# A change to a kernel

A Trainium2 kernel in raw Bass. Each change is traced through the code before it is run; then its result is given, and at the end why.

## The inputs

From the reference program:

~~~python
kernel_name = 'mk_xattn_seq_d2_seqx_r4_65af5c'
~~~

The reference program's inputs, by name, type and shape:

~~~text
x: float32 [4, 1024, 256]
ctx_1024: float32 [4, 154, 256]
L0_xattn_Wq1: float32 [256, 256]
L0_xattn_Wkv1: float32 [256, 512]
L0_xattn_Wo1: float32 [256, 256]
L0_xattn_bo1: float32 [256]
L0_xattn_Wq2: float32 [256, 256]
L0_xattn_Wkv2: float32 [256, 512]
L0_xattn_Wo2: float32 [256, 256]
L0_xattn_bo2: float32 [256]
L0_xattn_Wff1: float32 [256, 2048]
L0_xattn_bff1: float32 [2048]
L0_xattn_Wff2: float32 [1024, 256]
L0_xattn_bff2: float32 [256]
L0_xattn_ln1_s: float32 [256]
L0_xattn_ln1_b: float32 [256]
L0_xattn_ln2_s: float32 [256]
L0_xattn_ln2_b: float32 [256]
L0_xattn_ln3_s: float32 [256]
L0_xattn_ln3_b: float32 [256]
L1_xattn_Wq: float32 [256, 256]
L1_xattn_bq: float32 [256]
L1_xattn_Wk: float32 [256, 256]
L1_xattn_bk: float32 [256]
L1_xattn_Wv: float32 [256, 256]
L1_xattn_bv: float32 [256]
~~~

## The kernel

This version passes the check below. Parts that the changes do not touch are left out, as marked.

~~~python
from contextlib import ExitStack
import concourse.bass as bass
from concourse import mybir
F32 = mybir.dt.float32
BF16 = mybir.dt.bfloat16
F32R = mybir.dt.float32r
ALU = mybir.AluOpType
ACT = mybir.ActivationFunctionType
AX_X = mybir.AxisListType.X
P = 128
B, S, D = 4, 1024, 256
H, DH = 16, 16
KD = D // P
CTX = 154
CT = CTX // 2
NCT = B * 2
CH = 256
TT = CH // P
NCH = B * S // CH
G = 4
W = P // G
VW = DH + 1
HG = H // G
CPB = S // CH
NU = NCH * HG
KT = S // P
SLOTS = HG * KT
PAIRS = G * TT
FF = 4 * D
FM = FF // P
PR2 = 5
PR = 4
EPS = 1e-5
SCALE = 64 ** -0.5
GELU_A = 1.702
PART_AT = ((0, 1, 2), (2, 1, 0))
STACK = ((0, 1, 0), (1, 2, 2))
ROWS = 6 * DH
SHIFT = 2
MAX_LAG, ATT_LAG, MID_LAG, CROSS_LAG, LAST_LAG = 4, 5, 6, 7, 8
NIT = NCH + LAST_LAG
PRE_STEPS, MID_STEPS, CROSS_STEPS, LAST_STEPS = 8, 9, 36, 26
PRE_AT, CROSS_AT, LAST_AT = (1, 5, 22), (0, 0, 24), (1, 1, 32)
CROSS_LOAD, DEN_LOAD, DEN_INV, LAST_LOAD = 26, 25, 27, 29
SUB = 3
PV_PLACE, LAST_PLACE = 1, 1
LEAD = 2
MAX_LAST, MAX_PAIRED, MAX_TURN = 18, 19, 21
O_STORE, UNIT_LOAD = 0, 2
CT_STEPS = 3
K2_STEP = CT_STEPS + 2
M_STEP = K2_STEP + 8
V2_STEP = M_STEP + 6
V2_STORE = V2_STEP + NCT
FF1_STEP = V2_STORE + 2
FF1_PIECES = 4
SETUP_STEPS = FF1_STEP + KD * FF1_PIECES
SETUP_AT = ([i for i in range(M_STEP)] + [SLOTS // 2 + 2 * i for i in range(6)]
            + [SLOTS + 2 + 3 * i for i in range(NCT + 1)]
            + [2 * SLOTS - 2] + [2 * SLOTS + 2 + 3 * i for i in range(KD * FF1_PIECES)])
def setup_steps(n, slot):
    return SETUP_AT.count(SLOTS * (n - MAX_LAG) + slot)
def stages(n):
    return (n < NCH, MAX_LAG <= n < NCH + ATT_LAG) + tuple(
        0 <= n - lag < NCH for lag in (ATT_LAG, MID_LAG, CROSS_LAG, LAST_LAG))
def share(total, slot, at):
    if slot < at[0] or total == 0:
        return 0
    return 1 + min(total - 1, max(0, -(-(total - 1) * (slot + 1 - at[1]) // (at[2] - at[1]))))
def max_tiles(place):
    return min(2 * PAIRS, -(-(place + 1) * 2 * PAIRS // (MAX_LAST + 1)))
def max_unit(n, at):
    unit = HG * (n - ATT_LAG) + at // (SUB * KT) + LEAD
    return (unit if 0 <= unit < NU else None), at % (SUB * KT)
def xattn_kernel(nc, t, out):
    ctx = ExitStack()
    with ctx:
        def sb(name, shape, dt=F32):
            return ctx.enter_context(nc.sbuf_tensor(name, shape, dt))
        def ps(name, shape):
            return ctx.enter_context(nc.psum_tensor(name, shape, F32))
        def sem(name):
            return ctx.enter_context(nc.semaphore(name))
        parts_s = nc.dram_tensor("parts_s", (2, B * P * 3, KD, S), BF16).ap()
        v_s = nc.dram_tensor("v_s", (B * S, H * VW), F32).ap()
        o1_s = nc.dram_tensor("o1_s", (NCH * H * W, CH), F32).ap()
        q2_s = nc.dram_tensor("q2_s", (NCH * P * 3, KD, CH), BF16).ap()
        o2_s = nc.dram_tensor("o2_s", (NCH * H * W, CH), F32).ap()
        k2_s = nc.dram_tensor("k2_s", (P * 3, B, KD * CTX), BF16).ap()
        v2_s = nc.dram_tensor("v2_s", (B * CTX, H * VW), F32).ap()
        m_s = nc.dram_tensor("m_s", (D + 1, B * CTX), F32).ap()
        vp_s = nc.dram_tensor("vp_s", (B * CTX, D), F32).ap()
        ident = sb("ident", [P, P])
        neghalf = sb("neghalf", [P, TT])
        wq1 = sb("wq1", [P, KD, D])
        wkv1 = sb("wkv1", [P, KD, 2 * D])
        wo1 = sb("wo1", [P, KD, D])
        wq2 = sb("wq2", [P, KD, D])
        wo2 = sb("wo2", [P, KD, D])
        with nc.sbuf_tensor("early", [P, 2, KD * 2 * FF], F32) as early_full:
            early = [early_full[:, i, :] for i in range(2)]
        wff1 = [sb(f"wff1_{part}", [P, KD, 2 * FF], F32R) for part in ("hi", "lo")]
        y3 = [sb(f"y3_{part}", [P, KD, CH], F32R) for part in ("hi", "lo")]
        wff2 = sb("wff2", [P, FM, D])
        bo1 = sb("bo1", [P, D])
        bo2 = sb("bo2", [P, D])
        bff2 = sb("bff2", [P, D])
        cols = sb("cols", [P, 2 * FM + 8 * KD])
        bff1 = cols[:, 0:2 * FM]
        ln_s, ln_b = [cols[:, 2 * FM + 3 * KD * i:2 * FM + 3 * KD * (i + 1)].rearrange(
            "p (l k) -> p l k", l=3) for i in range(2)]
        bql, bkl = [cols[:, 2 * FM + KD * i:2 * FM + KD * (i + 1)] for i in (6, 7)]
        b_tanh = sb("b_tanh", [P, FM])
        b_half = sb("b_half", [P, FM])
        ones = sb("ones", [1, P])
        qst = sb("qst", [ROWS + SHIFT, H, CH], BF16)
        kst = sb("kst", [ROWS + SHIFT, H, S], BF16)
        vg = sb("vg", [P, HG, KT, G * VW])
        probs = sb("probs", [P, PR, G, CH])
        o_sb = sb("o_sb", [P, 2, CH])
        mxh = sb("mxh", [P, PAIRS, 2])
        mxq = sb("mxq", [P, PAIRS])
        sh_hi = sb("sh_hi", [PAIRS, P], BF16)
        sh_lo = sb("sh_lo", [PAIRS, P], BF16)
        pre_x = sb("pre_x", [P, TT, D])
        pre_st = sb("pre_st", [P, TT, 6])
# ... lines 127 to 144 left out
        q2st_full = sb("q2st", [P, H, CH], BF16)
        q2st = q2st_full[0:ROWS + SHIFT, :, :]
        k2st = sb("k2st", [ROWS + SHIFT, H, CTX], BF16)
        v2_full = sb("v2", [P, 2, H * VW])
        v2 = v2_full[0:CT, :, :]
# ... lines 150 to 196 left out
        def ff1_piece(part, i):
            k, n = divmod(i, FF1_PIECES)
            cols_ = slice(n * 2 * FF // FF1_PIECES, (n + 1) * 2 * FF // FF1_PIECES)
            return part[:, k, cols_], ff1_raw[k][:, cols_]
        ps_max = [ps(f"ps_max{i}", [P, 512]) for i in range(2)]
        ps_s = [ps(f"ps_s{i}", [P, 512]) for i in range(2)]
        ps_o = ps("ps_o", [P, 512])
# ... lines 204 to 262 left out
        g_mx = sem("att_max")
        g_mp = sem("att_max_of_pairs")
        g_mT = sem("att_max_turned")
        g_shi = sem("att_shift_hi")
        g_slo = sem("att_shift_lo")
        g_shl = sem("att_shift_loaded")
# ... lines 269 to 271 left out
        g_o = sem("att_o_copied")
# ... lines 273 to 330 left out
        def q2_heads(f):
            h0 = 3 * (f % Q2F)
            return f // Q2F, h0, min(3, H - h0)
        def run(body, iterations):
            for n in iterations:
                body(n, n % 2, stages(n), stages(n - 1)[2], stages(n + 1))
        def walk(n, flags, setup, pre, mid, cross, last, att_work, max_work, tail, loads=lambda slot: None,
                 late_last=False):
            has_pre, has_max, has_att, has_mid, has_cross, has_last = flags
            def pre_mid():
                work = mid(n - MID_LAG, has_pre) if has_mid else iter(())
                for _ in range(3 * has_mid):
                    next(work)
                    yield
                if has_pre:
                    yield from pre(n)
                yield from work
# ... lines 348 to 351 left out
            ]
            def advance(i, slot, place=0, places=1):
                work, total, at = chains[i]
                at = [x * places for x in at]
                now = slot * places + place
                for _ in range(share(total, now - 1, at), share(total, now, at)):
                    next(work)
# ... lines 359 to 378 left out
        def _(sp):
            def wt(w):
                return w.rearrange("(k p) n -> p k n", p=P)
            def row(v):
                return v.partition_broadcast(P)
            def load_x(p, dst, done):
                sp.dma_start(dst[:, :, :], t["x"].rearrange("b s d -> (b s) d").rearrange(
                    "(c i p) d -> c p i d", i=TT, p=P)[p]).then_inc(done, 16)
            def load_weight(dst, name, done):
                sp.dma_start(dst, wt(t[name])).then_inc(done, 16)
            def load_bias(dst, name):
                sp.dma_start(dst, row(t[name])).then_inc(s_load3, 16)
            def store_parts(p, kind, tile):
                b, c = divmod(p, CPB)
                sp.dma_start(parts_s[kind].rearrange("(b p t) k (c s) -> b c p (t k) s", b=B, p=P, s=CH)[b, c],
                             tile[:, :, :].rearrange("p t (k s) -> p (t k) s", k=KD)).then_inc(a_qkst, 16)
            def store_v(p):
                sp.dma_start(v_s.rearrange("(c i p) n -> c p i n", i=TT, p=P)[p],
                             v_sb[:, :, :, :].rearrange("p i h w -> p i (h w)")).then_inc(a_vst, 16)
# ... lines 398 to 470 left out
            def load_stack(unit):
# ... lines 472 to 475 left out
                if c:
                    sp.wait_ge(g_s, (unit - HG + 1) * 2 * KT)
                if c % CPB == 0:
                    sp.dma_start(kst[0:3 * DH, heads, :], parts_s[1].rearrange(
                        "(b a j x) k s -> b a k x j s", b=B, a=2, j=G)[b, a, k]).then_inc(g_stack[g], 16)
                    for i, part in enumerate(STACK[1]):
                        sp.dma_start(kst[(3 + i) * DH:(4 + i) * DH, heads, :], parts_s[1].rearrange(
                            "(b a j d t) k s -> b a k t d j s", b=B, a=2, j=G, t=3)[b, a, k, part]
                                     ).then_inc(g_stack[g], 16)
                sp.dma_start(qst[0:3 * DH, heads, :], parts_s[0].rearrange(
                    "(b a j x) k (c s) -> b a k c x j s", b=B, a=2, j=G, s=CH)[b, a, k, c % CPB]).then_inc(g_stack[g], 16)
                for i, part in enumerate(STACK[0]):
                    sp.dma_start(qst[(3 + i) * DH:(4 + i) * DH, heads, :], parts_s[0].rearrange(
                        "(b a j d t) k (c s) -> b a k t c d j s", b=B, a=2, j=G, t=3, s=CH)[b, a, k, part, c % CPB]
                                 ).then_inc(g_stack[g], 16)
            def load_values(b, g):
                sp.wait_ge(a_vst, (b + 1) * CPB * 16)
                if b:
                    sp.wait_ge(g_av, (HG * (CPB * b - 1) + g + 1) * KT)
                sp.dma_start(vg[:, g, :, :], v_s.rearrange("(b k p) (g n) -> b g p k n", b=B, p=P, g=HG)[b, g]
                             ).then_inc(g_v[g], 16)
            def packed(which, rows):
                return (rows.rearrange("(r w) (c s) -> r c w s", w=W, c=P // H)[:, :, DH, :],
                        den_c[which][:, :])
            def load_den(which, rows):
                dram, tile = packed(which, rows)
                sp.dma_start(tile, dram).then_inc(c_den[which], 16)
            def store_inv(which, rows):
                dram, tile = packed(which, rows)
                sp.dma_start(dram, tile).then_inc(c_inv[which], 16)
            def load_sums(dst, rows, done):
                for k in range(KD):
                    sp.dma_start(dst[:, k, :], rows.rearrange("(k h w) s -> k h w s", k=KD, w=W)[k, :, 0:DH, :]
                                 ).then_inc(done, 16)
            def load_inv(dst, rows, done):
                for k in range(KD):
                    sp.dma_start(dst[:, k, :], rows.rearrange("(k h w) s -> k h w s", k=KD, w=W)[
                        k, :, DH:DH + 1, :].to_broadcast([P // DH, DH, CH])).then_inc(done, 16)
            def mid(o, has_pre):
# ... lines 515 to 518 left out
                for i in range(2):
                    sp.wait_ge(g_ost[i], (o + 1) * HG // 2 * 16)
                rows = o1_s.rearrange("(o r) s -> o r s", o=NCH)[o]
                load_den(0, rows)
# ... lines 523 to 553 left out
            def cross(o):
                for _ in range(14):
                    yield
                sp.wait_ge(c_slo, o + 1)
                for row_, part in ((ROWS, sh2_hi), (ROWS + 1, sh2_lo)):
                    sp.dma_start(q2st[row_:row_ + 1, :, :].rearrange("a h (i p) -> a (h i) p", i=TT),
                                 part[:, :]).then_inc(c_shl, 16)
# ... lines 561 to 567 left out
            def store_o2(o, e):
                sp.wait_ge(c_o, o * 4 + 2 * e + 2)
                sp.dma_start(o2_s.rearrange("(o e g p) s -> o e p g s", e=2, g=2, p=P)[o, e],
                             o2_sb[:, e, :].rearrange("p (g s) -> p g s", g=2)).then_inc(c_ost, 16)
            def o2_rows(o):
                return o2_s.rearrange("(o r) s -> o r s", o=NCH)[o]
            def load_last_den(o):
                sp.wait_ge(c_ost, (o + 1) * 32)
                load_den(1, o2_rows(o))
            def store_last_inv(o):
                sp.wait_ge(c_rd[1], o + 1)
                store_inv(1, o2_rows(o))
            def load_last(o):
                sp.wait_ge(c_s3, o)
                load_sums(oT2, o2_rows(o), c_o2)
                b = o // (S // CH)
                sp.dma_start(m3_b[:, :], m_s[D:D + 1, :].rearrange("a (b n) -> b a n", b=B)[b]).then_inc(c_o2, 16)
                sp.dma_start(m3[:, :, :], m_s[0:D, :].rearrange("(k p) (b n) -> b p k n", p=P, b=B)[b]).then_inc(c_o2, 16)
            def load_last_inv(o):
                sp.wait_ge(c_s3, o)
                sp.wait_ge(c_inv[1], (o + 1) * 16)
                load_inv(den2, o2_rows(o), c_o2)
                sp.wait_ge(c_av3, o)
                sp.dma_start(vp[:, :, :], vp_s.rearrange("(b a p) n -> b p a n", b=B, p=CT)[
                    o // (S // CH)]).then_inc(c_o2, 16)
            def last(o):
                for _ in range(LAST_STEPS - 1):
                    yield
                sp.wait_ge(c_out, (o + 1) * 2)
                sp.dma_start(out.rearrange("b s d -> (b s) d").rearrange(
                    "(c i p) d -> c p i d", i=TT, p=P)[o], xb[:, :, :]).then_inc(c_outst, 16)
                yield
            def store_o(unit):
                sp.wait_ge(g_o, unit + 1)
                sp.dma_start(o1_s[unit * P:(unit + 1) * P, :], o_sb[:, unit % 2, :]).then_inc(g_ost[unit % 2], 16)
            def body(n, u, flags, att_before, after):
                has_max, has_att = flags[1:3]
                first = HG * (n - ATT_LAG)
                def max_work(at):
                    unit, place = max_unit(n, at)
                    if unit is not None and place == MAX_TURN:
                        sp.wait_ge(g_slo, unit + 1)
                        heads = slice(unit % HG * G, (unit % HG + 1) * G)
                        for row_, part in ((ROWS, sh_hi), (ROWS + 1, sh_lo)):
                            sp.dma_start(qst[row_:row_ + 1, heads, :].rearrange("a j (q p) -> a (j q) p", p=P),
                                         part[:, :]).then_inc(g_shl, 16)
                def loads(slot):
                    if after[4] and slot == CROSS_LOAD:
                        load_cross(n + 1 - CROSS_LAG)
                    g, at = divmod(slot, KT)
                    done = first + g - 1
                    if at == O_STORE and 0 <= done < NU and (has_att or att_before):
                        store_o(done)
                    if at == UNIT_LOAD and 0 <= done and done + HG < NU:
                        load_stack(done + HG)
                        if (done // HG + 1) % CPB == 0:
                            load_values((done // HG + 1) // CPB, done % HG)
                    if after[5]:
                        for at, step in ((DEN_LOAD, load_last_den), (DEN_INV, store_last_inv),
                                         (LAST_LOAD, load_last), (SLOTS - 1, load_last_inv)):
                            if slot == at:
                                step(n + 1 - LAST_LAG)
                walk(n, flags, setup_work, pre, mid, cross, last, lambda slot, place: None, max_work, lambda: None, loads)
            head()
            setup_work = setup()
            run(body, range(MAX_LAG, NIT))
            sp.wait_ge(c_outst, NCH * 16)
        @block.gpsimd
        def _(pool):
            nc.gpsimd.memset(ident[:, :], 0.0).then_inc(s_const, 1)
            pool.wait_ge(s_const, 1)
            nc.gpsimd.affine_select(out=ident[:, :], in_=ident[:, :], compare_op=ALU.not_equal, fill=1.0, base=0,
                                    pattern=[[-1, P]], channel_multiplier=1).then_inc(s_const, 1)
            nc.gpsimd.memset(neghalf[:, :], -0.5).then_inc(s_const, 1)
            nc.gpsimd.memset(ones[:, :], 1.0).then_inc(s_const, 1)
            v = v_sb[:, :, :, :]
            nc.gpsimd.memset(v, 0.0).then_inc(s_const, 1)
            pool.wait_ge(s_const, 5)
            nc.gpsimd.memset(v[:, :, :, DH:DH + 1], 1.0).then_inc(s_const, 1)
            def head():
# ... lines 648 to 653 left out
                for i, tile in enumerate((kst, k2st)):
                    nc.gpsimd.memset(tile[ROWS:ROWS + SHIFT, :, :], 1.0).then_inc(s_ones, 1)
                    pool.wait_ge(s_ones, i + 1)
                nc.gpsimd.memset(v2_all, 0.0).then_inc(s_zero, 1)
# ... lines 658 to 683 left out
            def rstd(mean_var, var_eps, rstd_, ready, eps_done, done, count):
                pool.wait_ge(ready, count * 2)
                nc.gpsimd.tensor_scalar(var_eps[:, :], mean_var[:, :, 1], EPS, 0.0, ALU.add, ALU.add).then_inc(eps_done, 1)
                pool.wait_ge(eps_done, count)
                nc.gpsimd.tensor_tensor(rstd_[:, :], var_eps[:, :], neghalf[:, :], ALU.pow).then_inc(done, 1)
            def parts(x, part, at, copied, hi_ready, rest_ready, mid_ready, lo_ready, count, copies):
                hi, mid, lo = [part[:, i, :] for i in at]
                pool.wait_ge(hi_ready, count)
                pool.wait_ge(copied, copies)
                nc.gpsimd.tensor_tensor(x[:, :], x[:, :], hi, ALU.subtract).then_inc(rest_ready, 1)
                pool.wait_ge(rest_ready, count)
                nc.gpsimd.tensor_copy(mid, x[:, :]).then_inc(mid_ready, 1)
                pool.wait_ge(mid_ready, count)
                nc.gpsimd.tensor_tensor(lo, x[:, :], mid, ALU.subtract).then_inc(lo_ready, 1)
            def pre(p):
                yield
                rstd(pre_mv, pre_ve, pre_rs, a_mv, a_ve, a_rs, p + 1)
                for _ in range(3):
                    yield
                pool.wait_ge(a_qkst, p * 32)
                for i in range(2):
                    parts(qk_f[i], qk_parts[i], PART_AT[i], a_f[i], a_hi[i], a_rest[i], a_mid[i], a_lo[i], p + 1,
                          p - MAX_LAG + 1)
                    yield
                for _ in range(2):
                    yield
            def add_bias(dst, x, bias, done):
                for i in range(TT):
                    last = nc.gpsimd.tensor_tensor(dst[:, i, :], x[:, i, :], bias[:, :], ALU.add)
                last.then_inc(done, 1)
# ... lines 714 to 726 left out
            def cross(o):
                for _ in range(CROSS_STEPS):
                    yield
            def last_by(u):
                def last(o):
                    pool.wait_ge(c_outst, o * 16)
                    add_bias(xb, x1[u], bo2, c_xb[1])
                    for _ in range(4):
                        yield
                    rstd(mv[1], ve[1], rs[1], c_mv[1], c_ve[1], c_rs[1], o + 1)
                    yield
                    pool.wait_ge(c_x[1], o + 1)
                    add_bias(xb, x2, bff2, c_xb[2])
                    for _ in range(LAST_STEPS - 5):
                        yield
                return last
            def body(n, u, flags, att_before, after):
                walk(n, flags, setup_work, pre, mid, cross, last_by(1 - u), lambda slot, place: None, lambda at: None,
                     lambda: None, late_last=True)
# ... lines 746 to 749 left out
        def _(act):
            at = 0
            for name in VECTORS:
                rows = t[name].shape[0] // P
                nc.scalar.dma_start(cols_n[at:at + rows, :], t[name].rearrange("(k p) -> k p", p=P)).then_inc(s_vec, 16)
                at += rows
            act.wait_ge(s_colT, 1)
            nc.scalar.copy(cols[:, :], ps_o[:, 0:2 * FM + 8 * KD]).then_inc(s_cols, 1)
            act.wait_ge(s_cols, 1)
            act.wait_ge(s_const, 6)
            def head():
                def head_affine(p):
                    act.wait_ge(a_T, p + 1)
                    affine(head_y[p % 2], ps_max[p % 2], 0, a_y)
# ... lines 764 to 827 left out
            def affine(dst, src, layer, done):
                for k in range(KD):
                    nc.scalar.activation(dst[:, k, :], src[:, k * CH:(k + 1) * CH], ACT.Identity,
                                         scale=ln_s[:, layer, k:k + 1], bias=ln_b[:, layer, k:k + 1]).then_inc(done, 1)
# ... lines 832 to 869 left out
            def cross_by(spare):
                def cross(o):
                    for _ in range(16):
                        yield
                    for h in range(H):
                        act.wait_ge(c_s, o * H + h + 1)
                        act.wait_ge(c_av, o * 4 + max(0, (h - PR2) // G + 1))
                        nc.scalar.activation(probs2[:, h % PR2, :], cross_banks[spare][h % 2][0:CT, :], ACT.Exp,
                                             scale=SCALE).then_inc(c_e, 1)
# ... lines 879 to 888 left out
            def last_by(spare):
                def last(o):
# ... lines 891 to 897 left out
                    for m in range(FM):
                        bank = last_banks[spare][m % 2]
                        act.wait_ge(c_f1, o * FM + m + 1)
                        act.wait_ge(c_h, o * FM + max(0, m - 1))
                        nc.scalar.activation(th[:, m % 2, :], bank[:, CH:2 * CH], ACT.Tanh, scale=GELU_A / 2,
                                             bias=b_tanh[:, m:m + 1]).then_inc(c_th, 1)
# ... lines 904 to 923 left out
            def body(n, u, flags, att_before, after):
                def exp_tile(step, pair):
                    act.wait_ge(g_s, 2 * step + pair + 1)
                    if step >= PR:
                        act.wait_ge(g_av, step - PR + 1)
                    nc.scalar.activation(probs[:, step % PR, 2 * pair:2 * pair + 2, :].rearrange("p j q -> p (j q)"),
                                         ps_s[pair][:, :], ACT.Exp, scale=SCALE).then_inc(g_e, 1)
                def o_copy(unit):
                    act.wait_ge(g_av, (unit + 1) * KT)
                    act.wait_ge(g_ost[unit % 2], unit // 2 * 16)
                    nc.scalar.copy(o_sb[:, unit % 2, :], ps_o[:, 0:CH]).then_inc(g_o, 1)
                def att_work(slot, place):
                    step = SLOTS * (n - ATT_LAG) + slot
                    if place == 0:
                        exp_tile(step, 0)
                        exp_tile(step, 1)
                    if slot % KT == 0 and slot and place == SUB - 1:
                        o_copy(step // KT - 1)
                def tail():
                    if flags[2]:
                        o_copy(HG * (n - ATT_LAG + 1) - 1)
                walk(n, flags, setup_work, pre_by(flags[3]), mid, cross_by(not flags[2]), last_by(not flags[2]), att_work,
                     lambda at: None, tail)
# ... lines 947 to 950 left out
        def _(dve):
            def head():
                def head_stat(p):
                    stat, mean_var = head_stats[p][:2]
                    dve.wait_ge(h_x[p], 16)
                    stats(head_x[p], stat, mean_var, a_st, a_mv, p * TT)
                def head_norm(p):
                    dve.wait_ge(a_rs, p + 1)
                    normalise(head_x[p], head_x[p], head_stats[p][1], head_stats[p][3], a_xn)
# ... lines 960 to 979 left out
                dve.wait_ge(s_ones, 2)
                nc.vector.memset(ps_o[:, :], 0.0).then_inc(s_ones, 1)
            def setup():
                for _ in range(K2_STEP):
# ... lines 984 to 1004 left out
            def stats(x, stat, mean_var, stat_done, mv_done, base):
                for i in range(TT):
                    nc.vector.bn_stats(stat[:, i, :], x[:, i, :]).then_inc(stat_done, 1)
                dve.wait_ge(stat_done, base + TT)
                for i in range(TT):
                    nc.vector.bn_aggr(mean_var[:, i, :], stat[:, i, :]).then_inc(mv_done, 1)
            def normalise(dst, x, mean_var, rstd_, done):
                for i in range(TT):
                    nc.vector.tensor_scalar(dst[:, i, :], x[:, i, :], mean_var[:, i, 0:1], rstd_[:, i:i + 1],
                                            ALU.subtract, ALU.mult).then_inc(done, 1)
            def pre(p):
                yield
                dve.wait_ge(a_x, (p - MAX_LAG + 1) * 16)
                stats(pre_x, pre_st, pre_mv, a_st, a_mv, p * 2)
                yield
                dve.wait_ge(a_rs, p + 1)
                normalise(pre_x, pre_x, pre_mv, pre_rs, a_xn)
                for _ in range(6):
                    yield
            def invert(which, o):
                dve.wait_ge(c_den[which], (o + 1) * 16)
                nc.vector.reciprocal(den_c[which][:, :], den_c[which][:, :]).then_inc(c_rd[which], 1)
            def norm_o(which, sums, invs):
                o_flat = sums[:, :, :].rearrange("p k s -> p (k s)")
                nc.vector.tensor_tensor(o_flat, o_flat, invs[:, :, :].rearrange("p k s -> p (k s)"),
                                        ALU.mult).then_inc(c_on[which], 1)
            def residual(which, dst, bank, x, o):
                dve.wait_ge(c_xb[which], o + 1)
                nc.vector.tensor_tensor(dst[:, :, :].rearrange("p i d -> p (i d)"), bank[:, :],
                                        x[:, :, :].rearrange("p i d -> p (i d)"), ALU.add).then_inc(c_x[which], 1)
                dve.wait_ge(c_x[which], o + 1)
# ... lines 1036 to 1055 left out
            def cross_by(spare):
                def cross(o):
                    yield
                    for f in range(2 * Q2F):
                        i, h0, nh = q2_heads(f)
                        dve.wait_ge(c_mt, o * 2 * Q2F + f + 1)
                        nc.vector.tensor_reduce(mx2[:, h0:h0 + nh, i], cross_max_banks[spare][f % 2][:, 0:nh * CTX].rearrange(
                            "p (h n) -> p h n", h=nh), AX_X, ALU.max).then_inc(c_mx, 1)
                        yield
                    dve.wait_ge(c_mT, o + 1)
                    negative(ps_cross[0:H * TT, 0:P], sh2_hi, sh2_lo, c_shi, c_slo, o + 1)
                    for _ in range(CROSS_STEPS - 13):
                        yield
                return cross
            def last_by(spare):
                def last(o):
# ... lines 1072 to 1084 left out
                    dve.wait_ge(c_y3hi, o + 1)
                    nc.vector.tensor_tensor(y3[1][:, :, :], den2[:, :, :], y3[0][:, :, :].bitcast(F32),
                                            ALU.subtract).then_inc(c_y3lo, 1)
                    yield
                    for m in range(FM):
                        dve.wait_ge(c_th, o * FM + m + 1)
                        dve.wait_ge(c_gb, o * FM + m + 1)
                        nc.vector.scalar_tensor_tensor(th[:, m % 2, :], th[:, m % 2, :], 1.0, gb[:, m % 2, :],
                                                       ALU.add, ALU.mult).then_inc(c_gt, 1)
                        dve.wait_ge(c_gt, o * FM + m + 1)
                        nc.vector.scalar_tensor_tensor(hT[:, m, :], last_banks[spare][m % 2][:, 0:CH], bff1[:, m:m + 1],
                                                       th[:, m % 2, :], ALU.add, ALU.mult).then_inc(c_h, 1)
                        yield
                    for _ in range(4):
                        yield
                    dve.wait_ge(c_f2, o + 1)
                    residual(2, x2, ps_last, xb, o)
                    yield
                    yield
                    dve.wait_ge(c_s3, o + 1)
                    nc.vector.tensor_reduce(mx3[:, :], ps_last[:, :].rearrange("p (i n) -> p i n", i=TT)[:, :, 0:CTX],
                                            AX_X, ALU.max).then_inc(c_mx3, 1)
                    dve.wait_ge(c_mx3, o + 1)
                    nc.vector.tensor_scalar(nm3[:, :], mx3[:, :], -1.0, None, ALU.mult).then_inc(c_nm3, 1)
                    yield
                    dve.wait_ge(c_e3, (o + 1) * TT)
                    nc.vector.reciprocal(inv3[:, :], sum3[:, :]).then_inc(c_inv3, 1)
                    yield
                    yield
                    dve.wait_ge(c_inv3, o + 1)
                    dve.wait_ge(c_av3, o + 1)
                    for i in range(TT):
                        nc.vector.scalar_tensor_tensor(xb[:, i, :], ps_last[:, i * D:(i + 1) * D], inv3[:, i:i + 1],
                                                       x2[:, i, :], ALU.mult, ALU.add).then_inc(c_out, 1)
                    yield
                    yield
                return last
            def negative(src, hi, lo, hi_done, lo_done, count):
                nc.vector.tensor_scalar(hi[:, :], src, -1.0, None, ALU.mult).then_inc(hi_done, 1)
                dve.wait_ge(hi_done, count)
                nc.vector.scalar_tensor_tensor(lo[:, :], src, -1.0, hi[:, :], ALU.mult, ALU.subtract).then_inc(lo_done, 1)
            def body(n, u, flags, att_before, after):
                def max_work(at):
                    unit, place = max_unit(n, at)
                    if unit is None:
                        return
                    for i in range(max_tiles(place - 1), max_tiles(place)):
                        dve.wait_ge(g_mt, unit * 2 * PAIRS + i + 1)
                        nc.vector.tensor_reduce(mxh[:, i // 2, i % 2:i % 2 + 1], ps_max[i % 2][:, :], AX_X,
                                                ALU.max).then_inc(g_mx, 1)
                    if place == MAX_PAIRED:
                        dve.wait_ge(g_mx, (unit + 1) * 2 * PAIRS)
                        nc.vector.tensor_reduce(mxq[:, :], mxh[:, :, :], AX_X, ALU.max).then_inc(g_mp, 1)
                    if place == MAX_TURN:
                        dve.wait_ge(g_mT, unit + 1)
                        dve.wait_ge(g_shl, unit * 32)
                        negative(ps_max[0][0:PAIRS, 0:P], sh_hi, sh_lo, g_shi, g_slo, unit + 1)
                def inverses(slot):
                    if after[5] and slot == DEN_INV:
                        invert(1, n + 1 - LAST_LAG)
                walk(n, flags, setup_work, pre, mid_by(1 - u, flags[5]), cross_by(not flags[2]), last_by(not flags[2]),
                     lambda slot, place: None, max_work, lambda: None, inverses, late_last=True)
            head()
            setup_work = setup()
            run(body, range(MAX_LAG, NIT))
        @block.tensor
        def _(pe):
            mm = nc.tensor.matmul
            def head():
                def head_turn(p):
                    pe.wait_ge(a_xn, (p + 1) * TT)
                    turn(ps_max[p % 2], head_x[p]).then_inc(a_T, 1)
                pe.wait_ge(s_const, 2)
                head_turn(0)
                head_turn(1)
                pe.wait_ge(s_vec, len(VECTORS) * 16)
                nc.tensor.transpose(ps_o[:, 0:2 * FM + 8 * KD], cols_n, ident[0:2 * FM + 8 * KD, 0:2 * FM + 8 * KD]
                                    ).then_inc(s_colT, 1)
                pe.wait_ge(s_load, 2 * 16)
                for p in range(MAX_LAG):
                    y = head_y[p % 2]
                    pe.wait_ge(a_y, (p + 1) * KD)
                    for i, w in enumerate((wq1, wkv1)):
                        pe.wait_ge(a_rest[i], p)
                        project(ps_s[i], w, y).then_inc(a_p[i], 1)
                    if p + 2 < MAX_LAG:
                        head_turn(p + 2)
                    pe.wait_ge(a_vc, p)
                    project_rows(ps_pre, y, wkv1[:, :, D:2 * D]).then_inc(a_v, 1)
            def setup():
                pe.wait_ge(s_load2, 5 * 16)
                for i in range(CT_STEPS):
                    if i >= 2:
                        pe.wait_ge(s_ctT, i - 1)
                    for c in range(3 * i, min(NCT, 3 * i + 3)):
                        for k in range(KD):
                            last = nc.tensor.transpose(ps_w[i % 2][:, k * CH + c % 3 * CT:k * CH + (c % 3 + 1) * CT],
                                                       ctx_n[:, c, k * P:(k + 1) * P], ident[0:CT, 0:CT])
                    last.then_inc(s_ct, 1)
                    yield
                for w in range(2):
                    pe.wait_ge(s_ctT, CT_STEPS - 1 + w)
                    for kf in range(KD):
                        for kg in range(KD):
                            last = nc.tensor.transpose(
                                ps_w[(CT_STEPS + w) % 2][:, kf * D + kg * P:kf * D + (kg + 1) * P],
                                wl_n[w + 1][:, kg, kf * P:(kf + 1) * P], ident[:, :])
                    last.then_inc(s_wt, 1)
                    yield
                pe.wait_ge(s_wlT, 2)
                half = B * CTX // 2
                for f in range(4):
                    m, span = f // 2, slice((f % 2) * half, (f % 2 + 1) * half)
                    pe.wait_ge(s_k2rest, f)
                    for k in range(KD):
                        last = mm(ps_last[:, 0:half], wkv2[:, k, m * P:(m + 1) * P], ctxT[k][:, span],
                                  start=(k == 0), stop=(k == KD - 1))
                    last.then_inc(s_k2, 1)
                    yield
                    pe.wait_ge(s_kpb, f)
                    for k in range(KD):
                        last = mm(ps_cross[:, 0:half], wlT[:, 0, k, m * P:(m + 1) * P], ctxT[k][:, span],
                                  start=(k == 0), stop=(k == KD - 1))
                    last.then_inc(s_kp, 1)
# ... lines 1209 to 1211 left out
                for g in range(2 * KD + 2):
# ... lines 1213 to 1215 left out
                    for k in range(KD):
                        w = wl_n[0][:, k, kf * P:(kf + 1) * P] if kf < KD else bql[:, k:k + 1]
                        last = mm(ps_w[g % 2][0:w.shape[1], 0:half], w, kp_all[:, k, span],
                                  start=(k == 0), stop=(k == KD - 1))
                    last.then_inc(s_m, 1)
                    yield
                for c in range(NCT):
                    pe.wait_ge(s_mc, 2 * KD + 1 + min(c, 1))
                    if c >= 2:
                        pe.wait_ge(s_vpb, c - 1)
                    for k in range(KD):
                        mm(ps_w[c % 2][0:CT, 0:D], ctxT[k][:, c * CT:(c + 1) * CT], wkv2[:, k, D:2 * D],
                           start=(k == 0), stop=(k == KD - 1))
                    for k in range(KD):
                        last = mm(ps_w[c % 2][0:CT, D:2 * D], ctxT[k][:, c * CT:(c + 1) * CT], wlT[:, 1, k, :],
                                  start=(k == 0), stop=(k == KD - 1))
                    last.then_inc(s_v2, 1)
# ... lines 1233 to 1237 left out
            def turn(bank, x):
                for k in range(KD):
                    for i in range(TT):
                        last = nc.tensor.transpose(bank[:, k * CH + i * P:k * CH + (i + 1) * P],
                                                   x[:, i, k * P:(k + 1) * P], ident[:, :])
                return last
            def project(bank, w, y):
                for m in range(KD):
                    for k in range(KD):
                        last = mm(bank[:, m * CH:(m + 1) * CH], w[:, k, m * P:(m + 1) * P], y[:, k, :],
                                  start=(k == 0), stop=(k == KD - 1))
                return last
            def project_rows(bank, y, w):
                for i in range(TT):
                    for k in range(KD):
                        last = mm(bank[:, i * D:(i + 1) * D], y[:, k, i * P:(i + 1) * P], w[:, k, :],
                                  start=(k == 0), stop=(k == KD - 1))
                return last
# ... lines 1256 to 1300 left out
            def cross_by(spare):
                def cross(o):
                    yield
                    pe.wait_ge(s_fflo, KD * FF1_PIECES)
                    for f in range(2 * Q2F):
                        if f == 0:
                            pe.wait_ge(c_q2stack, (o + 1) * 64)
                            pe.wait_ge(c_kv, (o + 1) * 64)
                            pe.wait_ge(c_o, o * 4)
                        else:
                            pe.wait_ge(c_mx, o * 2 * Q2F + f - 1)
                        i, h0, nh = q2_heads(f)
                        for j in range(nh):
                            last = mm(cross_max_banks[spare][f % 2][:, j * CTX:(j + 1) * CTX], q2st[0:ROWS, h0 + j, i * P:(i + 1) * P],
                                      k2st[0:ROWS, h0 + j, :], start=True, stop=True)
                        last.then_inc(c_mt, 1)
                        yield
                    pe.wait_ge(c_mx, (o + 1) * 2 * Q2F)
                    nc.tensor.transpose(ps_cross[0:H * TT, 0:P], mx2[:, :, :].rearrange("p h i -> p (h i)"),
                                        ident[:, :]).then_inc(c_mT, 1)
                    for _ in range(3):
                        yield
                    for h in range(H):
                        if h == 0:
                            pe.wait_ge(c_shl, (o + 1) * 32)
                        elif h % G == 1 and h > 1 and not spare:
                            pe.wait_ge(c_o, o * 4 + h // G)
                        else:
                            pe.wait_ge(c_e, o * H + h - spare)
                        at = h % (H // KD) * KD + h // (H // KD)
                        for a in range(2):
                            last = mm(cross_banks[spare][h % 2][0:CT, a * CH:(a + 1) * CH], k2st[:, at, a * CT:(a + 1) * CT],
                                      q2st[:, at, :], start=True, stop=True)
                        last.then_inc(c_s, 1)
                        yield
                        if h % G == 0 and h or h == H - 1:
                            g = max(0, h - 1) // G
                            pe.wait_ge(c_e, o * H + h + 1)
                            if g == 0:
# ... lines 1340 to 1342 left out
                            for a in range(2):
                                for j in range(G):
                                    i = G * g + j
                                    last = mm(ps_cross[j * W:j * W + VW, 0:CH],
                                              v2[:, a, i * VW:(i + 1) * VW], probs2[:, i % PR2, a * CH:(a + 1) * CH],
                                              start=(a == 0), stop=(a == 1), tile_position=(0, j * W))
# ... lines 1349 to 1351 left out
            def last_by(spare):
                def last(o):
# ... lines 1354 to 1365 left out
                    for m in range(FM):
                        if m > spare:
                            pe.wait_ge(c_h, o * FM + m - spare)
                        for part in range(2):
                            cols_ = slice((part * FM + m) * P, (part * FM + m + 1) * P)
                            terms = [(k, w, y) for k in range(KD) for w, y in ((0, 0), (0, 1), (1, 0))]
                            for i, (k, w, y) in enumerate(terms):
                                last = mm(last_banks[spare][m % 2][:, part * CH:(part + 1) * CH],
                                          wff1[w][:, k, cols_], y3[y][:, k, :],
                                          start=(i == 0), stop=(i == len(terms) - 1))
# ... lines 1376 to 1378 left out
                    for q in range(4):
                        i = q // 2
                        for m in range((q % 2) * FM // 2, (q % 2 + 1) * FM // 2):
                            last = mm(ps_last[:, i * D:(i + 1) * D], hT[:, m, i * P:(i + 1) * P], wff2[:, m, :],
                                      start=(m == 0), stop=(m == FM - 1))
                        if q == 3:
                            last.then_inc(c_f2, 1)
                        yield
                    yield
                    pe.wait_ge(c_x[2], o + 1)
                    turn(ps_last, x2).then_inc(c_T[2], 1)
                    yield
                    pe.wait_ge(c_y[2], o + 1)
                    for i in range(TT):
                        for k in range(KD):
                            mm(ps_last[:, i * CH:i * CH + CTX], den2[:, k, i * P:(i + 1) * P], m3[:, k, :],
                               start=(k == 0), stop=False)
                        last = mm(ps_last[:, i * CH:i * CH + CTX], ones[:, :], m3_b[:, :], start=False, stop=True)
                    last.then_inc(c_s3, 1)
                    yield
                    yield
                    pe.wait_ge(c_e3, (o + 1) * TT)
                    for a in range(2):
                        for i in range(TT):
                            last = nc.tensor.transpose(ps_last[0:CT, a * CH + i * P:a * CH + (i + 1) * P],
                                                       p3[:, i, a * CT:(a + 1) * CT], ident[:, :])
                    last.then_inc(c_pT, 1)
                    yield
                    pe.wait_ge(c_pTc, o + 1)
                    for i in range(TT):
                        for a in range(2):
                            last = mm(ps_last[:, i * D:(i + 1) * D], p3T[:, a, i * P:(i + 1) * P], vp[:, a, :],
                                      start=(a == 0), stop=(a == 1))
                    last.then_inc(c_av3, 1)
                    yield
                    yield
                return last
            def body(n, u, flags, att_before, after):
                def max_work(at):
                    unit, place = max_unit(n, at)
                    if unit is None:
                        return
                    c, g = divmod(unit, HG)
                    for i in range(max_tiles(place - 1), max_tiles(place)):
                        h, q, k = g * G + i // 2 // TT, i // 2 % TT, i % 2
                        if i == 0:
                            pe.wait_ge(g_stack[g], (c + 1 + c // CPB + 1) * 64)
                            pe.wait_ge(g_slo, unit)
                        pe.wait_ge(g_mx, unit * 2 * PAIRS + max(0, i - 1))
                        mm(ps_max[i % 2][:, :], qst[0:ROWS, h, q * P:(q + 1) * P],
                           kst[0:ROWS, h, k * 512:(k + 1) * 512], start=True, stop=True).then_inc(g_mt, 1)
                    if place == MAX_TURN:
                        pe.wait_ge(g_mp, unit + 1)
                        nc.tensor.transpose(ps_max[0][0:PAIRS, 0:P], mxq[:, :], ident[:, :]).then_inc(g_mT, 1)
                def scores(step, pair):
                    unit, kt = divmod(step, KT)
                    if step == 0 and pair == 0:
                        pe.wait_ge(s_ones, 3)
                    if kt == 0 and pair == 0:
                        pe.wait_ge(g_shl, (unit + 1) * 32)
                    pe.wait_ge(g_e, max(0, 2 * step + pair - 1))
                    for j in range(2):
                        h = unit % HG * G + 2 * pair + j
                        last = mm(ps_s[pair][:, j * CH:(j + 1) * CH], kst[:, h, kt * P:(kt + 1) * P],
                                  qst[:, h, :], start=True, stop=True)
                    last.then_inc(g_s, 1)
                def values(step):
                    unit, kt = divmod(step, KT)
                    c, g = divmod(unit, HG)
                    pe.wait_ge(g_e, 2 * step + 2)
                    if kt == 0:
                        pe.wait_ge(g_v[g], (c // CPB + 1) * 16)
                        pe.wait_ge(g_o, unit)
                    for j in range(G):
                        last = mm(ps_o[j * W:j * W + VW, 0:CH], vg[:, g, kt, j * VW:(j + 1) * VW],
                                  probs[:, step % PR, j, :], start=(kt == 0), stop=(kt == KT - 1),
                                  tile_position=(0, j * W))
                    last.then_inc(g_av, 1)
                def att_work(slot, place):
                    step = SLOTS * (n - ATT_LAG) + slot
                    if place == 0:
                        scores(step, 0)
                        scores(step, 1)
                    if slot and slot % 2 == 0 and place == PV_PLACE:
                        values(step - 2)
                        values(step - 1)
                def tail():
                    if flags[2]:
                        for step in range(SLOTS * (n - ATT_LAG + 1) - 2, SLOTS * (n - ATT_LAG + 1)):
                            values(step)
                walk(n, flags, setup_work, pre_by(flags[3], flags[4]), mid_by(flags[4] and flags[2]), cross_by(not flags[2]),
                     last_by(not flags[2]), att_work, max_work, tail)
            head()
            setup_work = setup()
            run(body, range(MAX_LAG, NIT))
VECTORS = ["L0_xattn_bff1"] + [f"L0_xattn_ln{i + 1}_{c}" for c in "sb" for i in range(3)] + [
    "L1_xattn_bq", "L1_xattn_bk"]
_INS = ["x", "ctx_1024"] + ["L0_xattn_" + s for s in (
# ... lines 1477 to 1479 left out
def kernel(**inputs):
# ... lines 1481 to 1486 left out
    for name in _INS:
        a = _np.ascontiguousarray(inputs[name])
        arrays[f"in_{name}_dram"] = a
        tensors[name] = nc.dram_tensor(f"in_{name}_dram", a.shape, _mybir.dt.from_np(a.dtype),
                                       kind="ExternalInput").ap()
    out = nc.dram_tensor("out_dram", (B, S, D), _mybir.dt.from_np(_np.dtype("float32")), kind="ExternalOutput").ap()
# ... lines 1493 to 1496 left out
~~~

## The check

Each version is built for the chip and then run in the instruction-level simulator with its race detector on. The run must end, and the outputs must be finite and agree with the reference within bounds. A version can fail by a data race, a semaphore race, a deadlock, NaN or inf, wrong values, a read of memory that it has not written, or a refusal by the build. The simulator fills memory that was never written with NaN and refuses most reads of bytes that still belong to an earlier tile. The race detector takes semaphore waits and drains, with what follows from them, as order. Queue order serves between TensorE's matmuls and transposes, except in the row-tile case below; on another engine it does not order a compute instruction's write after an earlier compute instruction's read, whatever the distance. It also counts as data races, when nothing orders them, two engines on one PSUM bank and 32-partition quadrant, reads included; two matmuls from different row tiles of one tiling mode into one bank and quadrant; and two Pool instructions in which different Q7 cores both read or both write the same 16 partitions, the cores being counted from each operand's start partition. A wait on an engine's compute instruction covers its earlier compute instructions. Most reads of SBUF or PSUM bytes last written under another tensor's name are refused, padding included.

## Change 1, to the kernel above

~~~diff
--- before.py
+++ after.py
@@ -45,7 +45,7 @@
 SUB = 3
 PV_PLACE, LAST_PLACE = 1, 1
 LEAD = 2
-MAX_LAST, MAX_PAIRED, MAX_TURN = 18, 19, 21
+MAX_LAST, MAX_PAIRED, MAX_TURN = 18, 19, 2
 O_STORE, UNIT_LOAD = 0, 2
 CT_STEPS = 3
 K2_STEP = CT_STEPS + 2
@@ -72,6 +72,9 @@
 def max_unit(n, at):
     unit = HG * (n - ATT_LAG) + at // (SUB * KT) + LEAD
     return (unit if 0 <= unit < NU else None), at % (SUB * KT)
+def turn_unit(n, at):
+    unit = HG * (n - ATT_LAG) + at // (SUB * KT) + LEAD - 1
+    return unit if 0 <= unit < NU and at % (SUB * KT) == MAX_TURN else None
 def xattn_kernel(nc, t, out):
     ctx = ExitStack()
     with ctx:
@@ -604,8 +607,8 @@
                 has_max, has_att = flags[1:3]
                 first = HG * (n - ATT_LAG)
                 def max_work(at):
-                    unit, place = max_unit(n, at)
-                    if unit is not None and place == MAX_TURN:
+                    unit = turn_unit(n, at)
+                    if unit is not None:
                         sp.wait_ge(g_slo, unit + 1)
                         heads = slice(unit % HG * G, (unit % HG + 1) * G)
                         for row_, part in ((ROWS, sh_hi), (ROWS + 1, sh_lo)):
@@ -1125,20 +1128,23 @@
                 nc.vector.scalar_tensor_tensor(lo[:, :], src, -1.0, hi[:, :], ALU.mult, ALU.subtract).then_inc(lo_done, 1)
             def body(n, u, flags, att_before, after):
                 def max_work(at):
+                    turned = turn_unit(n, at)
+                    if turned is not None:
+                        dve.wait_ge(g_mT, turned + 1)
+                        dve.wait_ge(g_shl, turned * 32)
+                        negative(ps_o[0:PAIRS, CH:CH + P], sh_hi, sh_lo, g_shi, g_slo, turned + 1)
                     unit, place = max_unit(n, at)
                     if unit is None:
                         return
                     for i in range(max_tiles(place - 1), max_tiles(place)):
+                        if i == 0:
+                            dve.wait_ge(g_mp, unit)
                         dve.wait_ge(g_mt, unit * 2 * PAIRS + i + 1)
                         nc.vector.tensor_reduce(mxh[:, i // 2, i % 2:i % 2 + 1], ps_max[i % 2][:, :], AX_X,
                                                 ALU.max).then_inc(g_mx, 1)
                     if place == MAX_PAIRED:
                         dve.wait_ge(g_mx, (unit + 1) * 2 * PAIRS)
                         nc.vector.tensor_reduce(mxq[:, :], mxh[:, :, :], AX_X, ALU.max).then_inc(g_mp, 1)
-                    if place == MAX_TURN:
-                        dve.wait_ge(g_mT, unit + 1)
-                        dve.wait_ge(g_shl, unit * 32)
-                        negative(ps_max[0][0:PAIRS, 0:P], sh_hi, sh_lo, g_shi, g_slo, unit + 1)
                 def inverses(slot):
                     if after[5] and slot == DEN_INV:
                         invert(1, n + 1 - LAST_LAG)
@@ -1415,6 +1421,11 @@
                 return last
             def body(n, u, flags, att_before, after):
                 def max_work(at):
+                    turned = turn_unit(n, at)
+                    if turned is not None:
+                        pe.wait_ge(g_mp, turned + 1)
+                        pe.wait_ge(g_slo, turned)
+                        nc.tensor.transpose(ps_o[0:PAIRS, CH:CH + P], mxq[:, :], ident[:, :]).then_inc(g_mT, 1)
                     unit, place = max_unit(n, at)
                     if unit is None:
                         return
@@ -1423,13 +1434,9 @@
                         h, q, k = g * G + i // 2 // TT, i // 2 % TT, i % 2
                         if i == 0:
                             pe.wait_ge(g_stack[g], (c + 1 + c // CPB + 1) * 64)
-                            pe.wait_ge(g_slo, unit)
                         pe.wait_ge(g_mx, unit * 2 * PAIRS + max(0, i - 1))
                         mm(ps_max[i % 2][:, :], qst[0:ROWS, h, q * P:(q + 1) * P],
                            kst[0:ROWS, h, k * 512:(k + 1) * 512], start=True, stop=True).then_inc(g_mt, 1)
-                    if place == MAX_TURN:
-                        pe.wait_ge(g_mp, unit + 1)
-                        nc.tensor.transpose(ps_max[0][0:PAIRS, 0:P], mxq[:, :], ident[:, :]).then_inc(g_mT, 1)
                 def scores(step, pair):
                     unit, kt = divmod(step, KT)
                     if step == 0 and pair == 0:
~~~

### Trace

1. The hunks, in order.
 - Constants: `MAX_TURN` goes from 21 to 2; `MAX_LAST` and `MAX_PAIRED` stay at 18 and 19.
 - New `turn_unit(n, at)`: the unit is one lower than in `max_unit`, and it answers only at place 2 of the 24 places.
 - SP `max_work`: the stores of `sh_hi`/`sh_lo` into `qst` rows 96 and 97 now follow `turn_unit` (`g_slo`, `g_shl`).
 - DVE `max_work`: `negative` moves to place 2 of the next unit and reads `ps_o[0:8, 256:384]`. Tile 0 gains `wait_ge(g_mp, unit)`.
 - PE `max_work`: the transpose of `mxq` moves to place 2 and writes `ps_o[0:8, 256:384]`, with waits on `g_mp` and `g_slo`.
 - PE: `g_slo` is dropped from the first max tile, and the old transpose into `ps_max[0]` is removed.

2. Unit numbers. SUB*KT = 24, HG = 4, NU = 64.
 - At n=4, `max_unit` gives unit 0 for at 48..71, and `turn_unit` gives 0 at at=74 (72//24 = 3; -4+3+1 = 0).
 - At n=5, at=2 gives turned 1, at=26 gives 2, and at=50 gives 3.
 - At the end, turned 63 comes at n=20, at=50, where `max_unit` gives 64, so None. The turn code precedes the `unit is None` return in DVE and PE, so the last unit is still turned. No unit is lost or done twice.

3. Does `mxq` or `mxh` get overwritten too early?
 - DVE writes `mxq` for unit U at place 19. Before that, at place 2 of the same unit, it waited `g_mT >= turned + 1` with turned = U-1, so the previous transpose has read `mxq`.
 - `mxh` is rewritten from tile 0 after `dve.wait_ge(g_mp, unit)`, which covers the reduce that read it.
 - Both close.

4. Does the dropped `g_slo` wait expose `ps_max`? Its purpose was the `negative` read of `ps_max[0]`, which has moved away. Tile 0 still waits `g_mx >= unit*16`, so every earlier reduce of both banks is done. Closed.

5. Does the `qst` shift arrive in time? Scores of unit U wait `g_shl >= (U+1)*32`. The turn of U sits at place 2 of attention unit U-1, about eight slots earlier. DVE rewrites `sh_hi` after `g_shl >= turned*32`. No cycle appears: PE's turn needs `g_mp` from place 19 of the unit before and an older `g_slo`.

6. Is the transpose operand legal? `mxq` is [128, 8], the identity is [128, 128], and the output is [8, 128] fp32 in PSUM, 512 bytes inside one 2 KiB bank. DVE reads one PSUM tensor and writes bf16 to SBUF. Legal.

7. Does the transpose break an accumulation group in `ps_o`? The Trainium skill's PSUM page says a `first_mm` write clears the bits of the whole bank in the quadrants it writes, here quadrant 0, where `values` j=0 accumulates.
 - `values` runs at even slots, `place == PV_PLACE` = 1, two steps behind. At slot 8, place 1, it issues kt=6 and kt=7 of the current unit, the latter with `stop`. The transpose follows at slot 8, place 2. The next unit's kt=0 comes at slot 10, place 1.
 - For slot 0, `tail()` has issued kt=6 and kt=7 of the previous iteration's last unit.
 - With at read as slot*3 + place (`walk` is partly left out, but the division by SUB*KT fixes it), the transpose falls between two groups. Sums are kept.

8. Who else touches bank `ps_o` in that gap? ACT does:
 - `act.wait_ge(g_av, (unit + 1) * KT)`
 - `nc.scalar.copy(o_sb[:, unit % 2, :], ps_o[:, 0:CH]).then_inc(g_o, 1)`
 
 It is issued at `slot % KT == 0 and slot and place == SUB - 1`, the same slot 8, place 2. It reads all 128 partitions, quadrant 0 included. Columns 0:256 and 256:384 are disjoint, but the PSUM page states that two engines on one bank and quadrant collide even on disjoint columns.

9. Is the copy ordered before the transpose? Trace n=5, slot 8: attention unit 0 ends and turned is 2.
 - PE issues `values(6)` and `values(7)`, bringing `g_av` to 8, and ACT may then start `o_copy(0)`, which raises `g_o` to 1.
 - PE next waits `g_mp >= 3` and `g_slo >= 2`, then transposes.
 - `g_mp` = 3 comes from the DVE reduce at place 19 of unit 2, that is at slot 6 of n=5; `g_slo` = 2 comes from place 2 of slot 0. Both DVE instructions precede slot 8 and depend on nothing that follows `o_copy(0)`.
 - PE's `scores(8, 0)` and `scores(8, 1)` wait `g_e >= 15` and `g_e >= 16`. Those increments come from the exp of step 7, issued before the copy on ACT.
 - The only wait on `g_o` is `pe.wait_ge(g_o, unit)` in `values` at kt=0, issued at slot 10, after the transpose.
 
 So nothing printed orders the ACT read with the PE write.

10. Could the opposite order hold, the copy after the transpose? The copy waits `g_av` = 8, which is carried by `values(7)`, issued before the transpose, and `g_ost` >= 0, which for unit 0 awaits no store. Neither includes `g_mT`. Both directions are open.

11. The same gap holds for DVE: `negative(ps_o[0:PAIRS, CH:CH + P], ...)` waits `g_mT` and `g_shl`, not `g_o`. Its two reads can overlap the ACT copy on the same bank and quadrant, and reads count.

12. Do the next group's `values` overlap `negative`? In mid-run, DVE reduces tile 2 at place 2 after `negative`, and PE's tile 4 at place 4 waits `g_mx >= base + 3`. A wait covers the engine's earlier instructions, so kt=0 at place 7 is ordered. For turned 63 there are no max tiles, so the printed lines show no such cover before `values` of unit 62 at slot 18. This is a second, later opening.

13. Is the first use of `ps_o` at n=4 sound? The head's DVE memset of `ps_o` precedes DVE's `g_mp` increment, which PE awaits. Attention has not begun there, so no copy is near. At n=5, slot 0, there is no earlier unit to copy. The first exposure is n=5, slot 8, and it repeats at almost every later unit.

14. Weighing. Numbers, operands and accumulation hold up. The fault met first is the PE transpose into bank `ps_o`, quadrant 0, against ACT's `o_copy` of the finished unit, with no `g_o` wait before the transpose. The missing order exists on every schedule. The DVE read against the same copy and the last-unit gap rank behind it. Left-out chain lines (`pre_by`, `walk`) could add order only by accident. The forecast is a data race of the PSUM bank kind.

Verdict before the run: it fails with a data race (chance of passing: 6 in 100).

### Result

The version failed with a data race.

~~~text
PsumBankConflict: PSUM bank conflict (core 0): Activation READ(ps_o) and the earlier PE WRITE(ps_o) both use PSUM bank 4, partitions 0-31, and nothing orders them: the earlier instruction is PE instruction #262 and engine Activation is only synchronized with PE instructions through #261.
Prior Instruction I-12939 :  PE Matmult wait:S[att_shift_lo]>=2 out=[dt.float32@ps_o_set+256:[[512, 8], [1, 128]]] in=[dt.float32@ident_set:[[128, 128], [1, 128]], dt.float32@mxq_set:[[8, 128], [1, 8]]] start_tensor_calc=True stop_tensor_calc=True is_transpose=True tile_size=(128, 32) tile_position=(0, 0)  update:S[att_max_turned]++1
Current Instruction I-2721 : ACT TensorCopy wait:S[att_o_stored0]>=0 out=[dt.float32@o_sb_set:[[512, 128], [1, 256]]] in=[dt.float32@ps_o_set:[[512, 128], [1, 256]]]  update:S[att_o_copied]++1
~~~

## Trying a fix

Step 9 found this: PE #262 is the transpose of turned 2, and ACT's `o_copy(0)` knows PE only through #261, the last `values(7)`. PE needs `g_o >= turned - 1` before the turn. Step 12's gap needs `g_slo` before the next `values`. Place 5 leaves ACT one slot.

~~~diff
--- before.py
+++ after.py
@@ -46,5 +46,5 @@
 PV_PLACE, LAST_PLACE = 1, 1
 LEAD = 2
-MAX_LAST, MAX_PAIRED, MAX_TURN = 18, 19, 2
+MAX_LAST, MAX_PAIRED, MAX_TURN = 18, 19, 5
 O_STORE, UNIT_LOAD = 0, 2
 CT_STEPS = 3
@@ -1426,4 +1426,5 @@
                         pe.wait_ge(g_mp, turned + 1)
                         pe.wait_ge(g_slo, turned)
+                        pe.wait_ge(g_o, max(0, turned - 1))
                         nc.tensor.transpose(ps_o[0:PAIRS, CH:CH + P], mxq[:, :], ident[:, :]).then_inc(g_mT, 1)
                     unit, place = max_unit(n, at)
@@ -1457,4 +1458,5 @@
                         pe.wait_ge(g_v[g], (c // CPB + 1) * 16)
                         pe.wait_ge(g_o, unit)
+                        pe.wait_ge(g_slo, min(NU, unit + 2))
                     for j in range(G):
                         last = mm(ps_o[j * W:j * W + VW, 0:CH], vg[:, g, kt, j * VW:(j + 1) * VW],
~~~

The `g_o` wait puts the copy before the transpose, and `g_mT` carries that order to `negative`. The `g_slo` wait closes the read before the next group at place 7, also for turned 63. Place 5 still lies between the groups. The main risk is a cycle through left-out chain steps; it is small, since the copy is issued a slot earlier. Hidden uses of `ps_o` are the lesser risk. Chance of passing: 87 in 100.

The patched version passed the check.

The run confirms the order of copy, transpose and `negative`; the patched version was not run on a chip. The patch cures the fault and gives up three places and the transpose's overlap with the copy. At place 5, tile 6 awaits only tile 4's reduce, so by the printed lines `values` needs its `g_slo` wait at every unit, not just for turned 63. The absence of a cycle rests on left-out chain steps, for which only the run speaks. The parts of the patch were run together, so the run does not show that place 5 is needed.

## Why change 1 failed

The check's rule decides: two engines on one PSUM bank and 32-partition quadrant need an order between them, and disjoint columns do not help. The original kernel turned in `ps_max[0]`, which after the head only PE and DVE touch by that name in the printed lines, with `g_slo` awaited before the next unit's tiles.

On a chip. A chip is harmed when the accesses overlap: the PSUM page records `PSUM_COLLISION` and wrong reads, even on disjoint columns.

The trace in hindsight. The forecast was right. Steps 8 and 9 decided it, and the message names exactly that pair.

Step 9 is false in "The only wait on `g_o` is `pe.wait_ge(g_o, unit)`": SP also has `sp.wait_ge(g_o, unit + 1)` in `store_o`. It is PE's only printed wait, and PE's transpose awaits nothing that follows from SP's wait for the copy just released.

The result settles the doubt about left-out lines in step 14 for this pair. Step 7 rests on the left-out `walk` for reading `at` as slot*3 + place. The DVE read of step 11 and the turned-63 gap of step 12 were not run to a report.

To carry over. When a scratch result moves into spare columns of a PSUM bank, list every other engine that uses any column of that bank and quadrant, and find the waits that order each new write and read, directly or through other engines, against each of its accesses, an evacuating copy that has only just been released included.
